# A change to a kernel

A Trainium2 kernel in raw Bass. Each change is traced through the code before it is run; then its result is given, and at the end why.

## The inputs

From the reference program:

~~~python
kernel_name = 'mk_adaln_attn_ffn_d1_seqx_r8_0cfcb1'
~~~

The reference program's inputs, by name, type and shape:

~~~text
x: float32 [8, 128, 128]
cond_1024: float32 [8, 128]
L0_cond_Wx: float32 [128, 128]
L0_cond_Wh: float32 [128, 128]
L0_cond_b: float32 [128]
L0_attn_latent_w: float32 [128, 36]
L0_attn_latent_b: float32 [36]
L0_attn_Wd_w: float32 [16, 128, 36]
L0_attn_Wd_b: float32 [16, 36]
L0_attn_out_w: float32 [576, 128]
L0_attn_out_b: float32 [128]
L0_cond2_conv_b: float32 [128]
L0_cond2_Wp: float32 [128, 128]
L0_cond2_bp: float32 [128]
L0_cond2_Ws: float32 [128, 64]
L0_cond2_bs: float32 [64]
L0_cond2_A_log: float32 [64]
L0_cond2_dt_log: float32 [64]
L0_cond2_Wo: float32 [64, 128]
L0_cond2_bo: float32 [128]
L0_ffn_Wqkv: float32 [6, 128, 3072]
L0_ffn_q_scale: float32 [6, 64]
L0_ffn_k_scale: float32 [6, 64]
L0_ffn_Wo: float32 [6, 1024, 128]
L0_ffn_ln_g: float32 [6, 128]
L0_ffn_ln_b: float32 [6, 128]
L0_ffn_W1: float32 [6, 128, 682]
L0_ffn_b1: float32 [6, 682]
L0_ffn_W2: float32 [6, 341, 128]
L0_ffn_b2: float32 [6, 128]
~~~

## The kernel

This version passes the check below. Parts that the changes do not touch are left out, as marked.

~~~python
from contextlib import ExitStack
import concourse.bass as bass
import numpy as np
from concourse import mybir
ALU = mybir.AluOpType
ACT = mybir.ActivationFunctionType
AX_X = mybir.AxisListType.X
F32 = mybir.dt.float32
BF16 = mybir.dt.bfloat16
F32R = mybir.dt.float32r
I32 = mybir.dt.int32
P = 128
NB = 8
T = 128
D = 128
MASKED = -1e30
AH, AL = 16, 36
ODD = 64
SN = 64
DEPTH, FH, FD, WIN = 6, 16, 64, 32
INNER = FH * FD
FI = 341
FI_CUTS = [(0, 128), (128, 256), (256, FI)]
HALF = FD // 2
UNITS = DEPTH * NB
PV_CUTS = [(0, 6), (6, 11), (11, 16)]
BANK = 512
TANH_CLAMP = 7.99881172180175781
SMALL_SQ = float(np.float32(0.0004) * np.float32(0.0004))
TANH_N = (-2.76076847742355e-16, 2.00018790482477e-13, -8.60467152213735e-11, 5.12229709037114e-08,
          1.48572235717979e-05, 6.37261928875436e-04, 4.89352455891786e-03)
TANH_Q = (1.19825839466702e-06, 1.18534705686654e-04, 2.26843463243900e-03, 4.89352518554385e-03)
BLOCKS = (TANH_N[0:4], TANH_N[3:7], TANH_Q)
CLEAR = ((0, 0, 0), (0, 2, 5), (0, 3, 8))
UPPER = -4096
REST_BANKS_H, REST_BANKS_X = (2, 3), (4, 6)
SUM_BANKS_X = REST_BANKS_H
OWN_BANKS = (5, 7)
Q_TERMS = 7
OFFSET = 12.0
UNROLL = 4
RING = 4
def constants():
    half = np.arange(0, FD, 2, dtype=np.float32)
# ... lines 45 to 49 left out
    scale = (base[None, :] ** power[:, None]).astype(np.float32)
# ... lines 51 to 58 left out
    return {
# ... lines 60 to 63 left out
        "masks": np.stack([np.tile(causal, (1, 4)), np.tile(window, (1, 4))], 1).astype(np.float32),
    }
def parts_of(c, mask):
    c = np.float32(c)
    upper = (c.view(np.int32) & np.int32(mask)).view(np.float32)
    return float(upper), float(c - upper)
def heads_of(tile, n, d=FD):
    return tile.rearrange("p (h d) -> p h d", d=d)
def program(nc, A, out):
    ctx = ExitStack()
    with ctx:
        def sb(name, shape, dt=F32):
            return ctx.enter_context(nc.sbuf_tensor(name, shape, dt))
        def sem(name):
            return ctx.enter_context(nc.semaphore(name))
        bank = ctx.enter_context(nc.psum_tensor("bank", [P, 8, BANK], F32))
# ... lines 80 to 120 left out
        X = sb("X", [P, NB, D])
        with nc.sbuf_tensor("diag_h", [P, 2, NB, D], F32R) as diag_h, nc.sbuf_tensor(
# ... lines 123 to 150 left out
        ss = sb("ss", [P, 4, 8])
        rs = sb("rs", [P, 4, 8])
        halfs = sb("halfs", [P, 8])
        eps = sb("eps", [P, 1])
        warm = sb("warm", [P, 2])
        qk = sb("qk", [P, 4, BANK])
        xm = sb("xm", [P, 2, D])
        xmb = sb("xmb", [P, 2, D])
        stats = sb("stats", [P, 2, 6])
        mv = sb("mv", [P, 2])
        rstd = sb("rstd", [P, 2])
        xn = sb("xn", [P, D])
        xnT = sb("xnT", [D, T])
        gate_in = sb("gate_in", [P, FI])
        gate_g = sb("gate_g", [P, FI])
        val = sb("val", [P, FI])
        hg = sb("hg", [P, FI])
        hgT = sb("hgT", [P, 3, T])
        o_fin = sb("o_fin", [P, NB, D])
        w_part = sb("w_part", [P, 2, 2, D], F32R)
        part = sb("part", [P, 2, NB])
        own_at = [0, 0]
        def own(which, *shape):
            size, at = int(np.prod(shape)), own_at[which]
            own_at[which] = at + size
            flat = bank[:, OWN_BANKS[which], at:at + size]
            if len(shape) == 1:
                return flat
            names = "abc"[:len(shape)]
            return flat.rearrange("p (%s) -> p %s" % (" ".join(names), " ".join(names)),
                                  **dict(zip(names[1:], shape[1:])))
        pre = own(0, NB)
        offset = sb("offset", [P, 2])
        offset16 = sb("offset16", [1, D + BANK], BF16)
        signs = sb("signs", [P, 2])
        f_keep = own(0, NB, 3, 4)
        f_add = sb("f_add", [P, NB, 3, 4])
# ... lines 188 to 201 left out
        h_now = sb("h_now", [P, NB])
# ... lines 203 to 212 left out
        minus_eye = qk[:, 2, 0:P]
        adds = [qkv_w[:, n, :].rearrange("p (n i c) -> p n i c", n=NB, c=3) for n in range(2)]
        bias_at = [tile[:, :, D - 1, 2] for tile in adds]
        chain = [qkv_w[:, n, :].rearrange("p (n i) -> p n i", n=NB) for n in range(2)]
        ring = nc.dram_tensor('diag_ring', (RING, P, 2, NB, D), F32, kind='Internal').ap()
# ... lines 218 to 224 left out
        pool_up = sem("pool_up")
        ones_ready = sem("ones_ready")
        xT_pe = sem("xT_pe")
        xT_sb = sem("xT_sb")
        cond_pe = sem("cond_pe")
        cond_ready = sem("cond_ready")
        bp_pe = sem("bp_pe")
        bpc_ready = sem("bpc_ready")
        rnn_const = sem("rnn_const")
        w_split = sem("w_split")
        rnn_op = sem("rnn_op")
        h_ready = sem("h_ready")
        split_h = sem("split_h")
        x_split = sem("x_split")
        guess_placed = sem("guess_placed_h")
        minus_placed = sem("minus_placed_h")
        diag_upper_h = sem("diag_upper_h")
        diag_lower_h = [sem("diag_lower_h%d" % half) for half in range(2)]
        diag_x_ready = [sem("diag_x%d" % half) for half in range(2)]
        zeros_ready = sem("zeros_ready")
        diag_x_sent = sem("diag_x_sent")
        ring_clear = sem("ring_clear")
        tri_h_first = sem("tri_h_first")
        tri_h_second = sem("tri_h_second")
        tri_x = sem("tri_x")
        x_scanned = sem("x_scanned")
        less_guess = sem("less_guess_x")
        tri_h_mid = sem("tri_h_mid")
        banks_begun = sem("banks_begun")
        sum_ready = [sem("sum_h"), sem("sum_x")]
        h_made = sem("h_made")
        h_static = sem("h_static")
        own_const = sem("own_const")
        guessed = sem("guessed_x")
        diff_ready = sem("diff_h")
        rest_ready = [sem("rest_h"), sem("rest_x")]
        rest_placed = [sem("rest_placed_h"), sem("rest_placed_x")]
# ... lines 262 to 328 left out
        val_ready = sem("val_ready")
        mul_ready = sem("mul_ready")
# ... lines 331 to 335 left out
        LAYER_LOADS = 7 * 16
        IN_CONST, IN_ATT, IN_GATE = 8 * 16, 11 * 16, 8 * 16
        block = ctx.enter_context(nc.Block())
        def slots(eng, units, stages, slot):
            def run(i):
                slot(i, i % 2, *(0 <= i - n < units for n in range(stages)), i < units - 1)
            for i in range(4):
                run(i)
            with eng.Fori(2, units // 2 - 1) as pair:
                slot(2 * pair, 0, *[True] * stages, True)
                slot(2 * pair + 1, 1, *[True] * stages, True)
            for i in range(units - 2, units + stages - 1):
                run(i)
        def value(eng, x):
            return x if isinstance(x, int) else eng.snap(x)
        def place(eng, unit):
            return value(eng, unit % NB), value(eng, unit // NB), value(eng, (unit // NB) % 2)
        def one(tile, n):
            return tile[:, n] if isinstance(n, int) else tile[:, bass.ds(n, 1)].rearrange(
                "p a n -> p (a n)")
        def column(name):
            return A[name].rearrange("(p a) -> p a", a=1)
        def over_rows(ap, n):
            return ap.rearrange("(a n) -> a n", a=1).to_broadcast([P, n])
        @block.sync
        def _(sp):
# ... lines 362 to 398 left out
                def row(name):
                    return A[name][bass.ds(layer, 1)]
# ... lines 401 to 410 left out
            def send_diagonals_x(step, slot):
                for d in range(2):
                    src = x_part[d][:, step, :] if isinstance(step, int) else x_part[d][:, bass.ds(step, 1), :].rearrange(
                        "p a n -> p (a n)")
                    dst = bass.AP(ring.tensor, (slot * P * 2 + d) * NB * D, [[2 * NB * D + 1, P], [D, NB], [1, 1]])
                    sp.dma_start(dst, src.unsqueeze(2), allow_slow_non_contiguous=True).then_inc(diag_x_sent, 16)
            def bring_diagonals_x(slot, half):
                rows = slice(4 * half, 4 * half + 4)
                sp.dma_start(diag[1][:, :, rows, :].bitcast(F32), ring[slot][:, :, rows, :]).then_inc(diag_x_ready[half], 16)
            def clear_ring(slot):
                for d in range(2):
                    sp.dma_start(ring[slot][:, d], o_fin[:]).then_inc(ring_clear, 16)
# ... lines 423 to 462 left out
        def _(pool):
# ... lines 464 to 470 left out
            pool.memset(signs[:, 0:1], 1.0)
            pool.memset(signs[:, 1:2], -1.0).then_inc(rnn_const, 1)
            pool.wait_ge(rnn_const, 1)
            for block_, series in enumerate(BLOCKS):
# ... lines 475 to 500 left out
            for layer in range(DEPTH):
                for n in range(2):
                    pool.tensor_tensor(rope_l[:, layer, 2 * n:2 * n + 2, :], rope[:, 2 * n:2 * n + 2, :],
                                       qk_scale[:, n, layer, :].unsqueeze(1).to_broadcast([P, 2, FD]), ALU.mult)
            pool.wait_ge(cond_ready, 1)
            for k in range(NB):
                pool.tensor_scalar(conv_w[:, k, :], wp[:], condT[:, k:k + 1], None, ALU.mult)
            def triangle(n, src, half, done):
                rows = slice(4 * half, 4 * half + 4)
                pool.tensor_tensor(tri[n][:, rows, :], upto[:].unsqueeze(1).to_broadcast([P, 4, D]),
                                   src[:, rows].unsqueeze(2).to_broadcast([P, 4, D]), ALU.mult).then_inc(done, 1)
            def place_sums_x(half, count):
                rows = slice(4 * half, 4 * half + 4)
                src = guess_x[:, rows, 1:]
                pool.wait_ge(guessed, count)
                pool.tensor_tensor(adds[1][:, rows, :, 1], src,
                                   offset[:, 0:1].unsqueeze(2).to_broadcast([P, 4, D]), ALU.add)
                pool.tensor_scalar(adds[1][:, rows, 0:D - 1, 2], src[:, :, 0:D - 1], -1.0, OFFSET, ALU.mult, ALU.add).then_inc(
                    sum_placed[1], 1)
            def diagonal(n, d, half, values, done):
                rows = slice(4 * half, 4 * half + 4)
                pool.tensor_tensor(diag[n][:, d, rows, :], eye[:].unsqueeze(1).to_broadcast([P, 4, D]),
                                   values.unsqueeze(2).to_broadcast([P, 4, D]), ALU.mult).then_inc(done, 1)
            def minus_h(half, count):
                rows = slice(4 * half, 4 * half + 4)
                pool.wait_ge(guess_placed, count)
                pool.tensor_tensor(adds[0][:, rows, 0:D - 1, 2], adds[0][:, rows, 0:D - 1, 1],
                                   signs[:, 1:2].unsqueeze(2).to_broadcast([P, 4, D - 1]), ALU.mult).then_inc(minus_placed, 1)
            def at_step(m):
                return xT[:, bass.ds(m, 1), :].rearrange("p a n -> p (a n)")
            pool.wait_ge(in_x, 64)
            pool.tensor_scalar(minus_eye, eye[:], -1.0, None, ALU.mult).then_inc(rnn_const, 1)
            pool.wait_ge(xT_sb, 2)
            for half in range(2):
                triangle(1, xT[:, 0, :], half, tri_x)
            place_sums_x(0, 1)
            place_sums_x(1, 2)
            for half in range(2):
                triangle(1, xT[:, 1, :], half, tri_x)
            with pool.Fori(0, T) as t:
                this, two = value(pool, t + 1), value(pool, 2 * t)
                counts = [value(pool, two + n) for n in (1, 2, 3, 4)]
                pool.wait_ge(h_static, this)
                triangle(0, h_now[:], 1, tri_h_second)
                pool.wait_ge(split_h, this)
                diagonal(0, 0, 0, part[:, 0, 0:4], diag_upper_h)
                diagonal(0, 1, 0, part[:, 1, 0:4], diag_lower_h[0])
                minus_h(0, counts[0])
                diagonal(0, 0, 1, part[:, 0, 4:8], diag_upper_h)
                pool.tensor_copy(hT[:, bass.ds(t, 1), :].rearrange("p a n -> p (a n)"), h_now[:]).then_inc(h_ready, 1)
                minus_h(1, counts[1])
                pool.wait_ge(x_scanned, this)
                place_sums_x(0, counts[2])
                place_sums_x(1, counts[3])
                for half in range(2):
                    triangle(1, at_step(value(pool, t + 2)), half, tri_x)
            pool.wait_ge(h_static, T + 1)
            pool.tensor_copy(hT[:, T, :], h_now[:]).then_inc(h_ready, 1)
            pool.wait_ge(in_att, IN_ATT)
            pool.wait_ge(xT_pe, 2)
            pool.tensor_tensor(x_tok[:], x_tok[:], outb[:].unsqueeze(1).to_broadcast([P, NB, D]),
                               ALU.add).then_inc(pool_up, 1)
            def keep(i, par, new, mid, old, ahead):
                if mid:
                    pool.wait_ge(a_x1, value(pool, i))
                    pool.tensor_copy(one(X1, value(pool, i - 1)), x1s[:, 1 - par, :]).then_inc(a_kept, 1)
            slots(pool, NB, 3, keep)
            def slot(i, par, new, score, mid, old, ahead):
                def link(ins, semaphore, count):
                    ins.then_inc(semaphore, 1)
                    pool.wait_ge(semaphore, count)
                i = value(pool, i)
                def chunk(c):
# ... lines 574 to 576 left out
                    o, c_, s_ = (r.rearrange("p (h s d) -> p h s d", s=2, d=HALF)
                                 for r in (qk[:, c, :], rot_c[:, c % 2, :], rot_s[:, c % 2, :]))
                    pool.tensor_tensor(o, c_, s_[:, :, ::-1, :], ALU.add).then_inc(rot_sum, 1)
                    heads_summed = value(pool, four + (c + 1))
                    pool.wait_ge(pool_up, 1)
# ... lines 582 to 586 left out
                    pool.tensor_tensor(heads_of(qk[:, c, :], 8), heads_of(qk[:, c, :], 8),
                                       rs[:, c, :].unsqueeze(2).to_broadcast([P, 8, FD]),
                                       ALU.mult).then_inc(qk_ready, 1)
                def norm():
                    half = place(pool, i - 2)[2]
                    pool.wait_ge(var_ready, i - 1)
                    link(pool.tensor_tensor(rstd[:, 0:1], mv[:, 1:2], eps[:], ALU.add), ln_link, i - 1)
                    pool.tensor_tensor(rstd[:, 1:2], rstd[:, 0:1], halfs[:, 0:1], ALU.pow).then_inc(rstd_ready, 1)
                    pool.tensor_tensor(xmb[:, par, :], xm[:, par, :], one(b2, half), ALU.add).then_inc(xmb_ready, 1)
                if new:
                    twelve = value(pool, 12 * i)
# ... lines 598 to 604 left out
        def _(act):
            act.wait_ge(xT_pe, 2)
            act.copy(xT[:, 0:T, 4:8].rearrange("c t b -> c b t"), heads_of(bank[:, 1, :], 4, T)).then_inc(xT_sb, 1)
            act.wait_ge(bp_pe, 1)
            act.activation(bpc[:], bank[:, 3, 0:1], ACT.Identity, bias=bp[:], scale=1.0).then_inc(bpc_ready, 1)
            def lower_h():
                for n in range(4, 8):
                    ins = act.activation(diag[0][:, 1, n, :], eye[:], ACT.Copy, scale=part[:, 1, n:n + 1])
                ins.then_inc(diag_lower_h[1], 1)
            def triangle_mid():
                for n in (2, 3):
                    ins = act.activation(tri[0][:, n, :], upto[:], ACT.Copy, scale=h_now[:, n:n + 1])
                ins.then_inc(tri_h_mid, 1)
            def take_sums_x(half, count):
                sums_ = bank[:, SUM_BANKS_X[half], :]
                act.wait_ge(sum_ready[1], count)
                act.activation(guess_x[:, 4 * half:4 * half + 4, 1:], sums_.rearrange("p (n k) -> p n k", k=D),
                               ACT.Identity, bias=offset[:, 1:2], scale=1.0).then_inc(guessed, 1)
                act.activation(bank[:, REST_BANKS_X[half], :], sums_, ACT.Identity, bias=offset[:, 0:1],
                               scale=-1.0).then_inc(less_guess, 1)
            def place_guess_h(half, count):
                act.wait_ge(sum_ready[0], count)
                act.activation(adds[0][:, 4 * half:4 * half + 4, :, 1], bank[:, half, :].rearrange("p (n k) -> p n k", k=D),
                               ACT.Identity, bias=offset[:, 0:1], scale=1.0).then_inc(guess_placed, 1)
            def place_rests_x(half, count):
                act.wait_ge(rest_ready[1], count)
                act.copy(adds[1][:, 4 * half:4 * half + 4, :, 0],
                         bank[:, REST_BANKS_X[half], :].rearrange("p (n i) -> p n i", i=D)).then_inc(rest_placed[1], 1)
            def place_rests_h(half, count):
                act.wait_ge(rest_ready[0], count)
                for m in range(2):
                    rows = slice(4 * half + 2 * m, 4 * half + 2 * m + 2)
                    act.copy(adds[0][:, rows, :, 0],
                             bank[:, REST_BANKS_H[half], 2 * m * D:2 * m * D + 2 * D].rearrange(
                                 "p (n i) -> p n i", i=D)).then_inc(rest_placed[0], 1)
            act.wait_ge(in_x, 64)
            act.wait_ge(rnn_const, 2)
            act.wait_ge(x_split, 1)
            act.wait_ge(banks_begun, 1)
            for half in range(2):
                take_sums_x(half, half + 1)
            place_rests_x(0, 1)
            place_rests_x(1, 2)
            with act.Fori(0, T) as t:
                this, two = value(act, t + 1), value(act, 2 * t)
                counts = [value(act, two + n) for n in (1, 2, 3, 4)]
                act.wait_ge(h_static, this)
                triangle_mid()
                place_guess_h(0, counts[0])
                place_guess_h(1, counts[1])
                act.wait_ge(split_h, this)
                lower_h()
                place_rests_h(0, counts[0])
                place_rests_h(1, counts[1])
                act.wait_ge(sum_placed[1], counts[1])
                act.wait_ge(rest_placed[1], counts[1])
                take_sums_x(0, counts[2])
                take_sums_x(1, counts[3])
                act.wait_ge(x_scanned, this)
                place_rests_x(0, counts[2])
                place_rests_x(1, counts[3])
            def latent(i, par, new, mid, old, ahead):
                i = value(act, i)
                four = value(act, 4 * i)
                two = value(act, 2 * i)
                def exp(n, sub):
                    act.wait_ge(a_sub, sub)
                    act.activation(prob[:, 1024 * n:1024 * n + 1024], prob[:, 1024 * n:1024 * n + 1024], ACT.Exp,
                                   scale=float(D // AH) ** -0.5).then_inc(a_exp, 1)
                def probs(c):
                    act.wait_ge(a_pT, four + (c - 3))
                    act.copy(probT[:, 4 * c:4 * c + 4, :], heads_of(bank[:, 4 + c % 2, :], 4, T)).then_inc(a_pTe, 1)
                if new:
                    act.wait_ge(a_kv, i + 1)
                    act.activation(kvT[:, par, :], bank[0:ODD + AL, 7, 0:T], ACT.Identity, bias=latb[:],
                                   scale=1.0).then_inc(a_kvT, 1)
                if mid:
                    exp(1, two)
# ... lines 683 to 696 left out
                if old:
                    b = value(act, i - 2)
                    act.wait_ge(g_proj, b + 1)
                    act.activation(one(gate_zb, b), bank[0:SN, 0, 0:T], ACT.Identity, bias=bpc[0:SN, :], scale=1.0)
                    act.activation(one(gate_u, b), bank[0:SN, 0, T:2 * T], ACT.Identity, bias=bs[:], scale=1.0)
                    act.activation(one(gate_c, b), bank[SN:2 * SN, 0, 0:T], ACT.Tanh, bias=bpc[SN:2 * SN, :],
                                   scale=1.0).then_inc(g_pre, 1)
                if mid:
                    act.wait_ge(a_zT, two - 1)
# ... lines 706 to 714 left out
            act.wait_ge(g_a, 1)
            act.activation(gate_e[:], gate_e[:], ACT.Exp, scale=-1.0).then_inc(g_a, 1)
            act.wait_ge(g_a, 2)
            act.activation(gate_e[:], gate_e[:], ACT.Ln, bias=1.0).then_inc(g_a, 1)
            def bring(unit, par):
                act.wait_ge(x_ready, unit + 1)
                act.copy(xs[:, par, :], one(X, place(act, unit)[0])).then_inc(xs_ready, 1)
            def shifted(unit, par):
                act.wait_ge(xT_ready, unit + 1)
                act.copy(xsT[0:64, par, :], bank[0:64, 4, 0:T])
                act.copy(xsT[64:128, par, 1:T], bank[64:128, 4, 0:T - 1]).then_inc(xsT_ready, 1)
            def slot(i, par, new, score, mid, old, ahead):
# ... lines 727 to 729 left out
                def square(c):
                    act.wait_ge(qkv_ready, value(act, 6 * i) + (c + 1))
                    if c >= 2 or score:
                        act.wait_ge(ss_ready, four + (c - 1))
                    act.activation(sq[:, c % 2, :], bank[:, c % 2, :], ACT.Square).then_inc(sq_ready, 1)
                def values(c):
                    act.wait_ge(qkv_ready, value(act, 6 * i) + (c + 5))
                    if mid:
                        act.wait_ge(pv_ready, 3 * i - 3)
                    act.copy(v_aug[:, par, 8 * c:8 * c + 8, 0:FD], heads_of(bank[:, c, :], 8)).then_inc(v_ready, 1)
                def exp(n, sub):
                    act.wait_ge(s_sub, sub)
                    act.activation(prob[:, 1024 * n:1024 * n + 1024], prob[:, 1024 * n:1024 * n + 1024], ACT.Exp,
                                   scale=8.0).then_inc(s_exp, 1)
                def probs(c):
                    act.wait_ge(pT_ready, four + (c - 7))
                    act.copy(probT[:, 4 * c:4 * c + 4, :], heads_of(bank[:, 4 + c % 2, :], 4, T)).then_inc(pT_copied, 1)
                def turned(c):
                    act.wait_ge(qkT_ready, four + (c - 3))
                    dst = (qT, kT)[c % 2]
                    h = 4 * (c // 2)
                    act.copy(dst[:, h:h + 4, :], heads_of(bank[:, 4 + c % 2, :], 4, T)).then_inc(qkT_copied, 1)
# ... lines 752 to 758 left out
                if old:
                    layer = place(act, i - 3)[1]
                    act.wait_ge(xnT_ready, i - 2)
                    act.activation(xnT[:], bank[:, 6, 0:T], ACT.Identity, scale=ln_g[:, bass.ds(layer, 1)],
                                   bias=ln_b[:, bass.ds(layer, 1)]).then_inc(xnT_copied, 1)
                if mid:
                    probs(0)
# ... lines 766 to 783 left out
                if old:
                    act.wait_ge(gate_ready, i - 2)
                    act.activation(gate_g[:], gate_in[:], ACT.Gelu).then_inc(gelu_ready, 1)
                if ahead:
                    bring(i + 1, 1 - par)
# ... lines 789 to 792 left out
                if old:
                    act.wait_ge(hgT_ready, i - 2)
                    act.copy(hgT[:, 0:2, :], heads_of(bank[:, 7, 0:2 * T], 2, T))
                    act.copy(hgT[0:FI - 256, 2, :], bank[0:FI - 256, 7, 2 * T:3 * T]).then_inc(hgT_copied, 1)
                if ahead:
                    shifted(i + 1, 1 - par)
# ... lines 799 to 808 left out
        def _(dve):
# ... lines 810 to 828 left out
            def step(ins):
                count[0] += 1
                ins.then_inc(rnn_op, 1)
                return count[0]
            def after(n):
                dve.wait_ge(rnn_op, n)
            def upper(dst, src):
                return step(dve.tensor_scalar(dst.bitcast(I32), src.bitcast(I32), UPPER, None, ALU.bitwise_and))
            def tt(dst, a, b, op):
                return step(dve.tensor_tensor(dst, a, b, op))
            def open_step(this):
                dve.wait_ge(h_made, this)
                dve.tensor_copy(h_now[:], h_own).then_inc(h_static, 1)
                dve.tensor_tensor(tri[0][:, 0:2, :], upto[:].unsqueeze(1).to_broadcast([P, 2, D]),
                                  h_own[:, 0:2].unsqueeze(2).to_broadcast([P, 2, D]), ALU.mult).then_inc(tri_h_first, 1)
                n_u = upper(part[:, 0, :], h_own)
                after(n_u)
                dve.tensor_tensor(part[:, 1, :], h_own, part[:, 0, :], ALU.subtract).then_inc(split_h, 1)
            def difference_h(half, count):
                sums_ = bank[:, half, :].rearrange("p (n k) -> p n k", k=D)
                dst = bank[:, REST_BANKS_H[half], :].rearrange("p (n k) -> p n k", k=D)
                placed = adds[0][:, 4 * half:4 * half + 4, :, 1]
                dve.wait_ge(guess_placed, count)
                dve.tensor_scalar(dst[:, :, 0:1], sums_[:, :, 0:1], -1.0, OFFSET, ALU.mult, ALU.add)
                dve.scalar_tensor_tensor(out=dst[:, :, 1:], in0=sums_[:, :, 0:D - 1], scalar=-OFFSET, in1=placed[:, :, 1:],
                                         op0=ALU.add, op1=ALU.subtract).then_inc(diff_ready, 1)
            def fold(n, a, b):
                return dve.tensor_reduce((pre, bias_at[0])[n][:, a:b], chain[n][:, a:b, :], AX_X, ALU.add)
            def placed_x(halves):
                dve.wait_ge(rest_placed[1], halves)
                dve.wait_ge(sum_placed[1], halves)
            def products(dst, a, b):
                return tt(dst, a.unsqueeze(3).to_broadcast([P, a.shape[1], 2, 2]),
                          b.unsqueeze(2).to_broadcast([P, a.shape[1], 2, 2]), ALU.mult)
            def tanh():
# ... lines 864 to 913 left out
                n_t = step(dve.tensor_tensor_scan(
                    fix_trace[:].rearrange("p n a k -> p (n a k)"), fix_keep.rearrange("p n a k -> p (n a k)"),
                    fix_add.rearrange("p n a k -> p (n a k)"), 0.0, ALU.mult, ALU.add))
                n_l = tt(quot_part[:, :, 1], nq, quot_part[:, :, 0], ALU.subtract)
                n_b = tt(q0_big, q0, big, ALU.mult)
# ... lines 919 to 921 left out
                after(n_b)
                tt(q_seq[:, :, Q_TERMS - 1], q0_big, small_x, ALU.add)
                after(n_t)
                tt(q_seq[:, :, 0], clamped, fix_trace[:, :, 1, 8], ALU.mult)
                after(tt(q_seq[:, :, 5], nq, fix_trace[:, :, 2, 9], ALU.mult))
                dve.tensor_tensor_scan(
                    q_trace.rearrange("p n k -> p (n k)"), q_keep.rearrange("p n k -> p (n k)"),
                    q_seq[:].rearrange("p n k -> p (n k)"), 0.0, ALU.mult, ALU.add).then_inc(h_made, 1)
            dve.wait_ge(rnn_const, 2)
            dve.wait_ge(in_x, 64)
# ... lines 932 to 938 left out
            after(upper(x_part[0], xT[:, 0:T, :]))
            dve.tensor_tensor(x_part[1], xT[:, 0:T, :], x_part[0], ALU.subtract).then_inc(x_split, 1)
            dve.tensor_copy(bias_at[1], rnn_b[:].to_broadcast([P, NB])).then_inc(x_split, 1)
            open_step(1)
            with dve.Fori(0, T // UNROLL) as turn:
                count[0] = 0
                dve.sem_clear(rnn_op)
                for u in range(UNROLL):
                    t = UNROLL * turn + u
                    this, two = value(dve, t + 1), value(dve, 2 * t)
                    counts = [value(dve, two + n) for n in (1, 2, 3, 4)]
                    quarters = [value(dve, 4 * t + n) for n in (1, 2, 3, 4)]
                    def placed_h(m):
                        dve.wait_ge(rest_placed[0], quarters[m])
                        if m % 2 == 0:
                            dve.wait_ge(minus_placed, counts[m // 2])
                    placed_x(counts[0])
                    n_x = step(fold(1, 0, 4))
                    for half in range(2):
                        difference_h(half, counts[half])
                    placed_x(counts[1])
                    fold(1, 4, 8).then_inc(x_scanned, 1)
                    after(n_x)
                    for m in range(4):
                        placed_h(m)
                        if m == 2:
                            dve.wait_ge(x_scanned, this)
                        n_h = step(fold(0, 2 * m, 2 * m + 2))
                    after(n_h)
                    tanh()
                    open_step(value(dve, t + 2))
            def maxima(n, ready, done_max, done_sub, count):
                scores = bank[:, 2:4, :].rearrange("p a (h t) -> p (a h) t", t=T)
                dve.wait_ge(ready, count + 1)
                dve.tensor_reduce(mx[:, n, :], scores, AX_X, ALU.max).then_inc(done_max, 1)
                dve.wait_ge(done_max, count + 1)
                dve.tensor_tensor(prob[:, 1024 * n:1024 * n + 1024].rearrange("p (h t) -> p h t", t=T), scores,
                                  mx[:, n, :].unsqueeze(2).to_broadcast([P, 8, T]), ALU.subtract).then_inc(done_sub, 1)
            def latent(i, par, new, mid, old, ahead):
                i = value(dve, i)
                if new:
                    for c in (0, 1):
                        dve.wait_ge(a_q, 2 * i + (c + 1))
                        dve.tensor_tensor(qT[0:ODD + AL, 4 * c:4 * c + 4, :], heads_of(bank[0:ODD + AL, c, :], 4, T),
                                          wdb[:, 4 * c:4 * c + 4].unsqueeze(2).to_broadcast([ODD + AL, 4, T]),
                                          ALU.add).then_inc(a_qT, 1)
                    maxima(0, a_s, a_mx, a_sub, 2 * i)
                if mid:
                    for c in (0, 1):
# ... lines 988 to 992 left out
                        dve.tensor_tensor(att[:, 8 * c * AL:8 * (c + 1) * AL].rearrange("p (h d) -> p h d", d=AL),
                                          y[:, :, 0:AL], rd.unsqueeze(2).to_broadcast([P, 8, AL]),
                                          ALU.mult).then_inc(a_norm, 1)
                if new:
                    maxima(1, a_s, a_mx, a_sub, 2 * i + 1)
                if mid:
                    j = value(dve, i - 1)
                    dve.wait_ge(a_o, i)
                    if not (isinstance(i, int) and i < 3):
                        dve.wait_ge(a_kept, i - 2)
                    dve.tensor_tensor(x1s[:, 1 - par, :], bank[:, 6, 0:D], one(x_tok, j), ALU.add).then_inc(a_x1, 1)
            dve.wait_ge(in_att, IN_ATT)
            dve.wait_ge(pool_up, 3)
            slots(dve, NB, 3, latent)
            last = [0]
            def link(ins):
                last[0] += 1
                ins.then_inc(g_v, 1)
                dve.wait_ge(g_v, last[0])
# ... lines 1012 to 1026 left out
            for c in (0, 1):
                dve.wait_ge(g_out, c + 1)
                dve.tensor_tensor(X[:, 4 * c:4 * c + 4, :], heads_of(bank[:, c, :], 4, D),
                                  bo2[:].unsqueeze(1).to_broadcast([P, 4, D]), ALU.add).then_inc(x_ready, NB // 2)
            def slot(i, par, new, score, mid, old, ahead):
                i = value(dve, i)
# ... lines 1033 to 1036 left out
                def rotate(c):
                    head = heads_of(bank[:, c % 2, :], 8)
                    dve.wait_ge(sq_ready, four + (c + 1))
                    if c >= 2 or score:
                        dve.wait_ge(rot_sum, twelve + (3 * c - 5))
                    for n, dst in ((0, rot_c), (1, rot_s)):
                        table = rope_l[:, bass.ds(layer, 1), 2 * (c % 2) + n, :]
                        ins = dve.tensor_tensor(heads_of(dst[:, c % 2, :], 8), head, table.to_broadcast([P, 8, FD]),
                                                ALU.mult)
                    ins.then_inc(rot_ready, 1)
                    dve.tensor_reduce(ss[:, c, :], heads_of(sq[:, c % 2, :], 8), AX_X, ALU.add).then_inc(ss_ready, 1)
                def normalise(c):
                    a, b = PV_CUTS[c]
                    o = bank[:, 6 + c % 2, 0:(b - a) * (FD + 1)].rearrange("p (h d) -> p h d", d=FD + 1)
                    rd = rden[:, a:b]
                    three = 3 * i + (c - 5)
                    dve.wait_ge(pv_ready, three)
                    dve.reciprocal(rd, o[:, :, FD]).then_inc(pv_den, 1)
                    dve.wait_ge(pv_den, three)
                    dve.tensor_tensor(heads_of(att[:, a * FD:b * FD], b - a), o[:, :, 0:FD],
                                      rd.unsqueeze(2).to_broadcast([P, b - a, FD]), ALU.mult).then_inc(att_ready, 1)
                if mid:
                    maxima(1, s_ready, s_max, s_sub, 2 * i - 3)
# ... lines 1060 to 1064 left out
                if new:
                    rotate(2)
                if mid:
                    normalise(0)
                    normalise(1)
                    normalise(2)
                if new:
                    rotate(3)
                if old:
                    batch_k, _, half_k = place(dve, i - 3)
                    bias = one(b1, half_k)
                    count = value(dve, 2 * i - 5)
                    dve.wait_ge(hg_ready, count)
                    dve.tensor_tensor(gate_in[:], bank[:, 7, 0:FI], bias[:, FI:2 * FI], ALU.add).then_inc(gate_ready, 1)
                    dve.wait_ge(hg_ready, count + 1)
                    dve.tensor_tensor(val[:], bank[:, 6, 0:FI], bias[:, 0:FI], ALU.add).then_inc(val_ready, 1)
                if old:
                    dve.wait_ge(val_ready, i - 2)
                    dve.wait_ge(gelu_ready, i - 2)
                    dve.tensor_tensor(hg[:], val[:], gate_g[:], ALU.mult).then_inc(mul_ready, 1)
                if mid:
                    mine = xm[:, par, :]
                    dve.wait_ge(o_ready, i - 1)
                    dve.tensor_tensor(mine, bank[:, 6, 0:D], one(X, place(dve, i - 2)[0]), ALU.add).then_inc(xm_ready, 1)
                    dve.wait_ge(sh_ready, i - 1)
                    dve.bn_stats(stats[:, 0, :], mine[:, 0:64])
                    dve.bn_stats(stats[:, 1, :], bank[:, 6, 0:64]).then_inc(st_link, 1)
                    both = value(dve, i - 1)
                    dve.wait_ge(ones_ready, 1)
                    dve.wait_ge(st_link, both)
                    dve.bn_aggr(mv[:], stats[:].rearrange("p a n -> p (a n)")).then_inc(var_ready, 1)
                if old:
                    dve.wait_ge(y_ready, i - 2)
                    dve.wait_ge(xmb_ready, i - 2)
                    dve.tensor_tensor(one(X, batch_k), bank[:, 7, 0:D], xmb[:, 1 - par, :], ALU.add).then_inc(x_ready, 1)
                if mid:
                    dve.wait_ge(rstd_ready, i - 1)
# ... lines 1102 to 1106 left out
            dve.wait_ge(x_ready, NB + UNITS)
            dve.tensor_tensor(o_fin[:], X[:], X1[:], ALU.add).then_inc(fin_ready, 1)
        @block.tensor
        def _(pe):
# ... lines 1111 to 1118 left out
            def times(dst, n, w, d, a, b):
                return pe.matmul(dst, w_part[:, n, w], diag[n][:, d, a:b, :].rearrange("p n k -> p (n k)"),
                                 start=False, stop=True, skip_group_check=True)
            def sums_x(half, count):
                pe.wait_ge(tri_x, count)
                pe.matmul(bank[:, SUM_BANKS_X[half], :], wx[:], tri[1][:, 4 * half:4 * half + 4, :].rearrange("p n k -> p (n k)"),
                          start=True, stop=True).then_inc(sum_ready[1], 1)
            def offset_h():
                for half in range(2):
                    pe.matmul(bank[:, half, :], offset16[:, 0:D], offset16[:, D:], start=True, stop=True,
                              skip_group_check=True)
            def sums_h(half, a, b):
                return pe.matmul(bank[:, half, (a - 4 * half) * D:(b - 4 * half) * D], wh[:],
                                 tri[0][:, a:b, :].rearrange("p n k -> p (n k)"), start=False, stop=True,
                                 skip_group_check=True)
            def rests_x(half, count, landed):
                a, b = 4 * half, 4 * half + 4
                at = bank[:, REST_BANKS_X[half], :]
                rows = at.rearrange("p (n k) -> p n k", k=D)
                pe.wait_ge(guessed, count)
                pe.wait_ge(less_guess, count)
                pe.matmul(rows, eye[:], guess_x[:, a:b, 0:D], start=False, stop=True, skip_group_check=True)
                pe.wait_ge(diag_x_ready[half], landed)
                for d in range(2):
                    for w in range(2):
                        ins = times(at, 1, w, d, a, b)
                ins.then_inc(rest_ready[1], 1)
# ... lines 1146 to 1156 left out
            rests_x(1, 2, 16)
            offset_h()
            with pe.Fori(0, T) as t:
                this, two = value(pe, t + 1), value(pe, 2 * t)
                counts = [value(pe, two + n) for n in (1, 2, 3, 4)]
                landed = value(pe, 16 * t + 32)
                quarters = [value(pe, 4 * t + n) for n in (2, 4)]
                pe.wait_ge(tri_h_first, this)
                sums_h(0, 0, 2)
                pe.wait_ge(tri_h_mid, this)
                sums_h(0, 2, 4).then_inc(sum_ready[0], 1)
                pe.wait_ge(tri_h_second, this)
                sums_h(1, 4, 8).then_inc(sum_ready[0], 1)
                for half in range(2):
                    pe.wait_ge(diff_ready, counts[half])
                    for d, made, count in ((0, diag_upper_h, counts[half]), (1, diag_lower_h[half], this)):
                        pe.wait_ge(made, count)
                        for w in range(2):
                            ins = times(bank[:, REST_BANKS_H[half], :], 0, w, d, 4 * half, 4 * half + 4)
                    ins.then_inc(rest_ready[0], 1)
                for half in range(2):
                    pe.wait_ge(rest_placed[0], quarters[half])
                    sums_x(half, counts[2 + half])
                pe.wait_ge(guess_placed, counts[1])
                offset_h()
                for half in range(2):
                    rests_x(half, counts[2 + half], landed)
            def transposed(dst, src, cols, n, done):
                for m in range(n):
                    ins = pe.transpose(dst[:, m * T:(m + 1) * T], src[:, cols + m * P:cols + (m + 1) * P], eye[:])
                ins.then_inc(done, 1)
            def prob_block(h):
                return 1024 * (h // 8) + 512 * (h % 2) + P * (h % 8 // 2)
            def probs_transposed(c, done):
                for m in range(4):
                    at = prob_block(4 * c + m)
                    ins = pe.transpose(bank[:, 4 + c % 2, m * T:(m + 1) * T], prob[:, at:at + P], eye[:])
                ins.then_inc(done, 1)
            def mask(which):
                for bnk in (2, 3):
                    pe.matmul(bank[:, bnk, :], eye16[:], masks[:, which, :], start=True, stop=True)
            def scores(n, q, k, width, done):
                for m in range(4):
                    for odd in (0, 1):
                        rows = slice(64 * odd, 64 * odd + width)
                        ins = pe.matmul(bank[:, 2 + odd, m * T:(m + 1) * T], q[rows, 4 * n + m, :], k(rows, 4 * n + m),
                                        start=False, stop=True, skip_group_check=True)
                ins.then_inc(done, 1)
            def latent(i, par, new, mid, old, ahead):
                later = not isinstance(i, int) or i >= 3
                i = value(pe, i)
                four = value(pe, 4 * i)
                two = value(pe, 2 * i)
                def probs(c):
                    pe.wait_ge(a_exp, two + (c // 2 - 1))
                    if c >= 2:
                        pe.wait_ge(a_pTe, four + (c - 5))
                    elif old:
                        pe.wait_ge(a_zTe, two + (c - 3))
                    probs_transposed(c, a_pT)
                def all_scores(n):
                    if n == 1 or mid:
                        pe.wait_ge(a_sub, two + n)
                    mask(0)
                    pe.wait_ge(a_qT, two + (n + 1))
                    scores(n, qT, lambda rows, m: kvT[rows, par, :], AL, a_s)
                if new:
                    hb = hT[:, 1:, bass.ds(i, 1)].rearrange("c t a -> c (t a)")
# ... lines 1225 to 1300 left out
            def turn(unit, par):
                pe.wait_ge(xs_ready, unit + 1)
                pe.transpose(bank[:, 4, 0:T], xs[:, par, :], eye[:]).then_inc(xT_ready, 1)
            def slot(i, par, new, score, mid, old, ahead):
# ... lines 1305 to 1313 left out
                def project(c):
                    at = (0, INNER, BANK, INNER + BANK, 2 * INNER, 2 * INNER + BANK)[c]
                    if c >= 2:
                        pe.wait_ge(rot_ready, four + (c - 1))
                    elif score:
                        pe.wait_ge(v_ready, two + (c - 1))
                    pe.matmul(bank[:, c % 2, :], xsT[:, par, :], w[:, at:at + BANK], start=True,
                              stop=True).then_inc(qkv_ready, 1)
                def probs(c):
                    if c % 2 == 0:
                        pe.wait_ge(s_exp, two + (c // 2 - 3))
                    if score:
                        pe.wait_ge(qkT_copied, four + (c - 3))
                    elif c < 2:
                        pe.wait_ge(attT_copied, two + (c - 5))
                    else:
                        pe.wait_ge(pT_copied, four + (c - 9))
                    probs_transposed(c, pT_ready)
                def turn_qk(c):
                    pe.wait_ge(qk_ready, four + (c - 3))
                    if c < 2 and old:
                        pe.wait_ge(attT_copied, two + (c - 5))
                    elif c >= 2 and mid:
                        pe.wait_ge(pT_copied, four + (c - 9))
                    elif c >= 2 or mid:
                        pe.wait_ge(qkT_copied, four + (c - 5))
                    transposed(bank[:, 4 + c % 2, :], qk[:, c, :], 0, 4, qkT_ready)
                def masked(n):
                    if n == 1 or mid:
                        pe.wait_ge(s_sub, two + (n - 2))
                    mask(1)
                def all_scores(n):
                    pe.wait_ge(qkT_copied, four + (2 * n - 2))
                    scores(n, qT, lambda rows, m: kT[rows, m, :], FD, s_ready)
                def values(c):
                    a, b = PV_CUTS[c]
# ... lines 1350 to 1362 left out
                def widen():
                    pe.wait_ge(xnT_copied, i - 2)
                    for c in (0, 1):
                        if mid:
                            pe.wait_ge(att_ready, 3 * i + (c - 4))
                        elif c == 0:
                            pe.wait_ge(x_ready, i + 5)
                        pe.matmul(bank[:, 7 - c, 0:FI], xnT[:], w1_k[:, (1 - c) * FI:(2 - c) * FI],
                                  start=True, stop=True).then_inc(hg_ready, 1)
                def turn_att(c):
                    pe.wait_ge(att_ready, 3 * i - 3)
                    pe.wait_ge(pT_copied, four + (c - 5))
                    transposed(bank[:, 4 + c, :], att, 512 * c, 4, attT_ready)
                def attention_out():
                    wo_j = o_w[:, bass.ds(place(pe, i - 2)[2], 1)]
                    pe.wait_ge(attT_copied, two - 2)
                    if old:
                        pe.wait_ge(val_ready, i - 2)
                    for m in range(8):
                        ins = pe.matmul(bank[:, 6, 0:D], attT[:, m, :], wo_j[:, :, m, :].rearrange("p a n -> p (a n)"),
                                        start=(m == 0), stop=(m == 7))
                    ins.then_inc(o_ready, 1)
                def turn_hidden():
                    pe.wait_ge(mul_ready, i - 2)
                    for m, (a, b) in enumerate(FI_CUTS):
                        ins = pe.transpose(bank[0:b - a, 7, m * T:(m + 1) * T], hg[:, a:b], eye[:])
                    ins.then_inc(hgT_ready, 1)
                def narrow():
                    pe.wait_ge(hgT_copied, i - 2)
                    for m, (a, b) in enumerate(FI_CUTS):
                        ins = pe.matmul(bank[:, 7, 0:D], hgT[0:b - a, m, :],
                                        w2_k[0:b - a, :, m, :].rearrange("p a n -> p (a n)"),
                                        start=(m == 0), stop=(m == 2))
                    ins.then_inc(y_ready, 1)
# ... lines 1397 to 1458 left out
_INS = ["x", "cond_1024", "L0_cond_Wx", "L0_cond_Wh", "L0_cond_b", "L0_attn_latent_w", "L0_attn_latent_b",
# ... lines 1460 to 1463 left out
_OUT = ((NB, T, D), "float32")
def kernel(**inputs):
# ... lines 1466 to 1471 left out
    for name, a in given.items():
        arrays[f"in_{name}"] = a
        aps[name] = nc.dram_tensor(f"in_{name}", a.shape, mybir.dt.from_np(a.dtype), kind="ExternalInput").ap()
    out = nc.dram_tensor("out_0", _OUT[0], F32, kind="ExternalOutput").ap()
# ... lines 1476 to 1478 left out
~~~

## The check

Each version is built for the chip and then run in the instruction-level simulator with its race detector on. The run must end, and the outputs must be finite and agree with the reference within bounds. A version can fail by a data race, a semaphore race, a deadlock, NaN or inf, wrong values, a read of memory that it has not written, or a refusal by the build. The simulator fills memory that was never written with NaN and refuses most reads of bytes that still belong to an earlier tile.

## Change 1, to the kernel above

~~~diff
--- before.py
+++ after.py
@@ -163,7 +163,6 @@
         xnT = sb("xnT", [D, T])
         gate_in = sb("gate_in", [P, FI])
         gate_g = sb("gate_g", [P, FI])
-        val = sb("val", [P, FI])
         hg = sb("hg", [P, FI])
         hgT = sb("hgT", [P, 3, T])
         o_fin = sb("o_fin", [P, NB, D])
@@ -237,7 +236,7 @@
         split_h = sem("split_h")
         x_split = sem("x_split")
         guess_placed = sem("guess_placed_h")
-        minus_placed = sem("minus_placed_h")
+        minus_placed = [sem("minus_placed_h%d" % half) for half in range(2)]
         diag_upper_h = sem("diag_upper_h")
         diag_lower_h = [sem("diag_lower_h%d" % half) for half in range(2)]
         diag_x_ready = [sem("diag_x%d" % half) for half in range(2)]
@@ -521,11 +520,10 @@
                 rows = slice(4 * half, 4 * half + 4)
                 pool.tensor_tensor(diag[n][:, d, rows, :], eye[:].unsqueeze(1).to_broadcast([P, 4, D]),
                                    values.unsqueeze(2).to_broadcast([P, 4, D]), ALU.mult).then_inc(done, 1)
-            def minus_h(half, count):
-                rows = slice(4 * half, 4 * half + 4)
+            def minus_h(count):
                 pool.wait_ge(guess_placed, count)
-                pool.tensor_tensor(adds[0][:, rows, 0:D - 1, 2], adds[0][:, rows, 0:D - 1, 1],
-                                   signs[:, 1:2].unsqueeze(2).to_broadcast([P, 4, D - 1]), ALU.mult).then_inc(minus_placed, 1)
+                pool.tensor_tensor(adds[0][:, 0:4, 0:D - 1, 2], adds[0][:, 0:4, 0:D - 1, 1],
+                                   signs[:, 1:2].unsqueeze(2).to_broadcast([P, 4, D - 1]), ALU.mult).then_inc(minus_placed[0], 1)
             def at_step(m):
                 return xT[:, bass.ds(m, 1), :].rearrange("p a n -> p (a n)")
             pool.wait_ge(in_x, 64)
@@ -545,15 +543,16 @@
                 pool.wait_ge(split_h, this)
                 diagonal(0, 0, 0, part[:, 0, 0:4], diag_upper_h)
                 diagonal(0, 1, 0, part[:, 1, 0:4], diag_lower_h[0])
-                minus_h(0, counts[0])
                 diagonal(0, 0, 1, part[:, 0, 4:8], diag_upper_h)
+                minus_h(counts[0])
                 pool.tensor_copy(hT[:, bass.ds(t, 1), :].rearrange("p a n -> p (a n)"), h_now[:]).then_inc(h_ready, 1)
-                minus_h(1, counts[1])
+                later = at_step(value(pool, t + 2))
+                for half in range(2):
+                    pool.wait_ge(sum_ready[1], counts[2 + half])
+                    triangle(1, later, half, tri_x)
                 pool.wait_ge(x_scanned, this)
                 place_sums_x(0, counts[2])
                 place_sums_x(1, counts[3])
-                for half in range(2):
-                    triangle(1, at_step(value(pool, t + 2)), half, tri_x)
             pool.wait_ge(h_static, T + 1)
             pool.tensor_copy(hT[:, T, :], h_now[:]).then_inc(h_ready, 1)
             pool.wait_ge(in_att, IN_ATT)
@@ -626,6 +625,11 @@
                 act.wait_ge(sum_ready[0], count)
                 act.activation(adds[0][:, 4 * half:4 * half + 4, :, 1], bank[:, half, :].rearrange("p (n k) -> p n k", k=D),
                                ACT.Identity, bias=offset[:, 0:1], scale=1.0).then_inc(guess_placed, 1)
+            def place_minus_h(count):
+                act.wait_ge(diff_ready, count)
+                act.activation(adds[0][:, 4:8, 0:D - 1, 2],
+                               bank[:, 1, :].rearrange("p (n k) -> p n k", k=D)[:, :, 0:D - 1], ACT.Identity,
+                               bias=offset[:, 1:2], scale=-1.0).then_inc(minus_placed[1], 1)
             def place_rests_x(half, count):
                 act.wait_ge(rest_ready[1], count)
                 act.copy(adds[1][:, 4 * half:4 * half + 4, :, 0],
@@ -655,6 +659,7 @@
                 act.wait_ge(split_h, this)
                 lower_h()
                 place_rests_h(0, counts[0])
+                place_minus_h(counts[1])
                 place_rests_h(1, counts[1])
                 act.wait_ge(sum_placed[1], counts[1])
                 act.wait_ge(rest_placed[1], counts[1])
@@ -951,7 +956,7 @@
                     def placed_h(m):
                         dve.wait_ge(rest_placed[0], quarters[m])
                         if m % 2 == 0:
-                            dve.wait_ge(minus_placed, counts[m // 2])
+                            dve.wait_ge(minus_placed[m // 2], this)
                     placed_x(counts[0])
                     n_x = step(fold(1, 0, 4))
                     for half in range(2):
@@ -1077,11 +1082,11 @@
                     dve.wait_ge(hg_ready, count)
                     dve.tensor_tensor(gate_in[:], bank[:, 7, 0:FI], bias[:, FI:2 * FI], ALU.add).then_inc(gate_ready, 1)
                     dve.wait_ge(hg_ready, count + 1)
-                    dve.tensor_tensor(val[:], bank[:, 6, 0:FI], bias[:, 0:FI], ALU.add).then_inc(val_ready, 1)
+                    dve.tensor_tensor(bank[:, 6, 0:FI], bank[:, 6, 0:FI], bias[:, 0:FI], ALU.add).then_inc(val_ready, 1)
                 if old:
                     dve.wait_ge(val_ready, i - 2)
                     dve.wait_ge(gelu_ready, i - 2)
-                    dve.tensor_tensor(hg[:], val[:], gate_g[:], ALU.mult).then_inc(mul_ready, 1)
+                    dve.tensor_tensor(hg[:], bank[:, 6, 0:FI], gate_g[:], ALU.mult).then_inc(mul_ready, 1)
                 if mid:
                     mine = xm[:, par, :]
                     dve.wait_ge(o_ready, i - 1)
@@ -1177,10 +1182,10 @@
                 for half in range(2):
                     pe.wait_ge(rest_placed[0], quarters[half])
                     sums_x(half, counts[2 + half])
-                pe.wait_ge(guess_placed, counts[1])
-                offset_h()
                 for half in range(2):
                     rests_x(half, counts[2 + half], landed)
+                pe.wait_ge(minus_placed[1], this)
+                offset_h()
             def transposed(dst, src, cols, n, done):
                 for m in range(n):
                     ins = pe.transpose(dst[:, m * T:(m + 1) * T], src[:, cols + m * P:cols + (m + 1) * P], eye[:])
@@ -1377,7 +1382,7 @@
                     wo_j = o_w[:, bass.ds(place(pe, i - 2)[2], 1)]
                     pe.wait_ge(attT_copied, two - 2)
                     if old:
-                        pe.wait_ge(val_ready, i - 2)
+                        pe.wait_ge(mul_ready, i - 2)
                     for m in range(8):
                         ins = pe.matmul(bank[:, 6, 0:D], attT[:, m, :], wo_j[:, :, m, :].rearrange("p a n -> p (a n)"),
                                         start=(m == 0), stop=(m == 7))
~~~

### Trace

1. The diff, hunk by hunk.
- The SBUF tile `val` is removed.
- `minus_placed` becomes two semaphores.
- Pool `minus_h` now covers rows 0:4 only and increments `minus_placed[0]`.
- Pool loop: `diagonal(0, 0, 1, ...)` comes before `minus_h(counts[0])`, the copy of `h_now` to `hT` follows, and `minus_h(1, ...)` is gone. The x triangles move ahead of `x_scanned`, behind waits on `sum_ready[1]`.
- ACT gains `place_minus_h`: it reads bank 1, writes `adds[0][:, 4:8, 0:D - 1, 2]` and increments `minus_placed[1]`. The call sits between the two `place_rests_h`.
- DVE waits on `minus_placed[m // 2]` for `this`.
- The FFN value half is computed in place in bank 6.
- PE `offset_h` moves behind `rests_x` and waits on `minus_placed[1]`.
- PE `attention_out` waits on `mul_ready` instead of `val_ready`.

2. `val` in bank 6. DVE does `tensor_tensor(bank[:, 6, 0:FI], bank[:, 6, 0:FI], bias[:, 0:FI], ALU.add)`. That has one PSUM input, one SBUF input and an fp32 PSUM output, which VectorE may do. 341 fp32 fit the 512 of a bank. The multiply reads bank 6 and SBUF `gate_g`, after `wait_ge(val_ready, i - 2)`. Could PE overwrite bank 6 before the multiply? The printed next writer is `attention_out`, which now waits for `mul_ready` at `i - 2`. Could that hang? `mul_ready` needs `gelu_ready`, which needs `gate_ready` and the first `widen` product. DVE issues the multiply before it waits for `o_ready`. The slot's full PE and ACT order is left out, so only this printed chain can be confirmed. It shows no cycle.

3. Values of `place_minus_h`. The lines setting `offset` are left out, but their use fixes the signs. `difference_h` computes `(sums - OFFSET) - placed`, and `placed` is bank + `offset[:, 0]`, which cancels if `offset[:, 0]` = -12. `take_sums_x` adds `offset[:, 1]` and `place_sums_x` adds `offset[:, 0]` back, so `offset[:, 1]` = +12. The new value is -B + 12, against the old -(B - 12). The Trainium skill's ScalarE page gives the affine step one rounding, so the magnitudes agree. Shapes are [128, 4, 127] on both sides. ACT may read PSUM.

4. Bank 1 ordering. ACT waits for `diff_ready` at `counts[1]`: 2 at t=0, 128 at t=63, 256 at t=127. DVE's two `difference_h` calls increment to 2t+1 and 2t+2, so DVE has left banks 0 and 1. PE wrote bank 1 before `sum_ready[0]`. PE's next write there is `offset_h`, behind `minus_placed[1]` at t+1. That increment also follows ACT's `place_guess_h` calls and DVE's reads of bank 0. Closed for both banks. The next `sums_h` is behind `offset_h` on PE's queue.

5. Writes of `adds[0]` column 2. Rows 4:8 were last read by DVE's `fold(0, ...)` in the trip before. ACT has waited `split_h` at t+1, which comes after that fold through `after(n_h)`, `h_made` and `open_step`. Pool's rows 0:4 have the same cover. DVE's m=0 fold waits for `minus_placed[0]` at t+1 and its m=2 fold for `minus_placed[1]` at t+1. Each semaphore has one incrementing engine and one increment a trip, so the counts match.

6. Triangles moved. The prologue takes `tri_x` to 4. In trip t, PE waits 2t+3 and 2t+4 and lifts `sum_ready[1]` to those counts; Pool then overwrites the matching half. At t=0 Pool waits 3 and 4, and its triangles give 5 and 6, which PE wants at t=1. At t=63 the waits are 129 and 130; at t=127 they are 257 and 258. PE's reads of `tri[1]` are finished in each case. `at_step` at t=127 has index 129, the same index as in the old line; the declaration of `xT` is left out.

7. Can the new Pool wait hang? PE's `sums_x` needs `rest_placed[0]`, hence ACT, `rest_ready[0]`, the diagonals and `diff_ready`. Pool has issued its three diagonals before the wait. DVE's `difference_h` needs `sum_placed[1]` at 2t+1, from Pool's previous trip. ACT's `place_minus_h` needs `diff_ready`, which PE's half 1 products need too. ACT's later `take_sums_x` needs `sum_placed[1]` at 2t+2, again from the previous trip. No cycle closes.

8. Waits lost with `minus_h(1, ...)`. Its increment stood behind every Pool instruction of the trip up to the copy, and DVE waited for it at m=2 with `counts[1]`. What did it cover?
- `part[:, 0, 4:8]` is read by `diagonal(0, 0, 1, ...)`. That is now ahead of `minus_h`, so `minus_placed[0]` covers it. It is closed also by PE's `diag_upper_h` wait leading to `rest_placed[0]`.
- `tri_h_second`'s read of `h_now` is earlier still, hence covered.
- `pool.tensor_copy(hT[...], h_now[:]).then_inc(h_ready, 1)` was between `minus_h(0, ...)` and `minus_h(1, ...)`. It is now behind the only Pool increment that DVE awaits.

9. Does something else hold DVE's overwrite of `h_now`? At the end of trip t, DVE runs `open_step(t + 2)`: it waits for `h_made`, which DVE increments itself, then does `dve.tensor_copy(h_now[:], h_own)`. For t=0, DVE's waits before it on other engines' semaphores are as follows.
- `rest_placed[1]` and `sum_placed[1]` at 1 and 2 come from the prologue.
- `guess_placed` at 1 and 2 comes from ACT.
- `rest_placed[0]` up to 4 comes from ACT over PE, whose latest Pool input is `diag_upper_h` at 2, issued before the copy.
- `minus_placed[0]` at 1 comes from the instruction before the copy.
- `minus_placed[1]` at 1 comes from ACT, which waits for DVE and the items above.

None is incremented by the copy or by a Pool instruction behind it. Pool's `tri_x` increments 5 and 6 are behind the copy, but PE awaits them only in trip 1. `sum_placed[1]` at 3 and 4 is awaited by DVE only in trip 1, after `open_step`. `h_ready` is awaited in no printed line of this loop. At t=64 the same holds: DVE awaits `sum_placed[1]` at 129 and 130, made in trip 63.

10. Could queue order close it? Pool and DVE are separate instruction streams joined only by semaphores, as the Trainium skill's architecture page says. Completion of `minus_h` says nothing of the following copy. In time, `tanh()` makes the copy very likely to finish first, so wrong values are unlikely; yet the read of `h_now` on Pool and the write on DVE remain unordered. The body of `tanh` is partly left out. It takes no count, and the old code needed no wait there, because `minus_placed` supplied the order.

11. Weighing. Banks 0, 1 and 6, the counts, the values and the moved triangles close on the printed lines. The one open place is the write after read on `h_now`, from the first trip on: Pool's copy into `hT` against DVE's copy in the next `open_step`. It does not depend on data and stands on every schedule, as a missing order. The forecast is a data race report. The doubt left is an unseen wait in `tanh`.

Verdict before the run: it fails with a data race (chance of passing: 14 in 100).

### Result

The version failed with a data race.

~~~text
RaceCondition: Single-core race (core 0)
WRITE(h_now) without proper synchronization with prior op READ(h_now) which is Pool instruction #94, but this WRITE is only synchronized with Pool instructions through #93.
Prior Instruction I-417 :  PL TensorCopy out=[dt.float32@hT_set:R[Pool_tmp_422][[1032, 128], [1, 8]]] in=[dt.float32@h_now_set:[[8, 128], [1, 8]]]  update:S[h_ready]++1
Current Instruction I-2015 : DVE TensorCopy wait:S[h_made]>=R[DVE_tmp_2012] out=[dt.float32@h_now_set:[[8, 128], [1, 8]]] in=[dt.float32@bank_set+2782:[[4096, 128], [7, 8]]]  update:S[h_static]++1
~~~

## Trying a fix

Steps 8 to 10 found this: READ(h_now), Pool #94, is the loop's copy into hT; the DVE WRITE is the one in open_step. Order through #93 is minus_h. The copy must precede minus_h, whose minus_placed[0] increment DVE already awaits.

~~~diff
--- before.py
+++ after.py
@@ -545,6 +545,6 @@
                 diagonal(0, 1, 0, part[:, 1, 0:4], diag_lower_h[0])
                 diagonal(0, 0, 1, part[:, 0, 4:8], diag_upper_h)
+                pool.tensor_copy(hT[:, bass.ds(t, 1), :].rearrange("p a n -> p (a n)"), h_now[:]).then_inc(h_ready, 1)
                 minus_h(counts[0])
-                pool.tensor_copy(hT[:, bass.ds(t, 1), :].rearrange("p a n -> p (a n)"), h_now[:]).then_inc(h_ready, 1)
                 later = at_step(value(pool, t + 2))
                 for half in range(2):
~~~

The awaited minus_h now stands behind every Pool read of h_now and part in the trip, so DVE's m=0 wait orders them before open_step. The copy waits for nothing itself, and all counts, shapes and tile sizes stay the same, so no cycle arises. The remaining risk is a second fault hidden by the early stop: the in-place use of bank 6, or a left-out wait that relied on an old order. Chance of passing: 86 in 100.

The patched version passed the check.

The pass confirms that issuing the copy ahead of `minus_h(counts[0])` orders the read of `h_now` before the write in `open_step`; the patched version was not run on a chip. The swap cures the fault and keeps every part of the change. It gives up only the place of `minus_h`, now queued behind one more copy. By the printed counts, a `dve.wait_ge(h_ready, this)` before the loop's `open_step` would order the pair too; that version was not run.

## Why change 1 failed

The deciding rule is the message's: a write needs synchronization with the prior read. Before the change, `minus_h(1, counts[1])` stood behind the copy, and DVE awaited its `minus_placed` count at m=2.

By the Trainium skill's GPSIMD page, an instruction completes when all eight cores are done, and each core starts its next instruction after its share of the last. Both Pool instructions span all 128 partitions, so completion of `minus_h` covers the copy now ahead of it. Without the repair the order is missing on a chip as well.

The trace in hindsight. Step 8 decided it, by listing what the wait on the removed `minus_h(1, ...)` had covered. Its "the only Pool increment that DVE awaits" holds for increments of the same trip: DVE also awaits `sum_placed[1]`, made a trip earlier, as step 9 lists. Step 9 confirmed the gap count by count. The result settles the doubt about an unseen wait in the partly left-out `tanh`: none orders this pair. Step 2 rested partly on left-out slot order, and step 3 inferred the values of `offset`. The patched version keeps `place_minus_h`, the in-place sum in bank 6 and the moved triangles, and passes, so the check raised nothing against them. Step 10's view that wrong values are unlikely is a guess about timing, not run.

To carry over. When a signalled instruction moves to another engine, list every earlier instruction on its old queue whose reads or writes its semaphore also covered. Then check that each is still ordered before the instruction that conflicts with it, by an increment that the other engine awaits in time, directly or through a third engine.
